# Two graph attention layers over adjacency edges with residual and normalization

A Trainium2 kernel in raw Bass, and a series of changes to it. Each change is traced through the code, then its result is given.

The kernel runs five instruction queues (SP, Pool, Scalar, Vector and Tensor) that are ordered only by counting semaphores. The Tensor queue first packs the 2048-column adjacency matrix into words in PSUM: `word_places` fills banks 0 to 3 with word numbers, and `pack_part(c)` adds the four tiles of quarter `c`. The Vector queue takes the largest words of each tile with `largest_words`, and `direct_rows` turns them into row indices and raises `directs`, on which the Pool queue gathers rows by indirect DMA. Two layers then work through eight pairs of tiles: queries, edge scores, an exponential with a running total, weighted sums, projection, residual and row normalization. A guarded block on each queue, entered through `too_many`, recomputes everything densely when the edge lists overflow.

## The inputs

The reference program's inputs, by name, type and shape:

~~~text
x: float32 [2048, 256]
adj: bool [2048, 2048]
L0_gnn_Wq: float32 [256, 256]
L0_gnn_Wk: float32 [256, 256]
L0_gnn_Wv: float32 [256, 256]
L1_gnn_Wq: float32 [256, 256]
L1_gnn_Wk: float32 [256, 256]
L1_gnn_Wv: float32 [256, 256]
~~~

## The kernel

This version passes the check below. Parts that the changes do not touch are left out, as marked.

~~~python
import concourse.bass as bass
from concourse import mybir
from contextlib import ExitStack
F32 = mybir.dt.float32
BF16 = mybir.dt.bfloat16
F16 = mybir.dt.float16
FP8 = mybir.dt.float8e4
U32 = mybir.dt.uint32
I32 = mybir.dt.int32
ALU = mybir.AluOpType
ACT = mybir.ActivationFunctionType
AX = mybir.AxisListType.X
P = 128
N = 2048
D = 256
T = N // P
H = D // P
LAYERS = 2
EPS = 1e-5
BANK = 512
TRUE_AS_FP8 = 2.0 ** -9
NO_EDGE = -(2.0 ** 100)
G = 16
NW = N // G
WT = P // G
QUARTERS = 4
QT = T // QUARTERS
HALVES = 2
HT = T // HALVES
S = 2
KG = 8
KW = S * KG
KO = 8
SLOTS = S + KO
NOBODY = -NO_EDGE / 2
CODES = 2 * KW - S
CODE0 = 127 + 7
LR = KO + 1
PAIRS = T // 2
SETUP = 4
LIST_AT = (0, 64)
CONSTS = 14
LONG = 512
FIRST_PAIRS = 3
FIRST_ROWS = 2 * P * FIRST_PAIRS
AHEAD = 12
EARLY_PAIRS = 2
SHORT = 192
def edges_and_dense(nc, x, adj, wq, wk, wv, out):
    ctx = ExitStack()
    with ctx:
        def sb(name, shape, dt=F32):
            return ctx.enter_context(nc.sbuf_tensor(name, shape, dt))
        def sem(name):
            return ctx.enter_context(nc.semaphore(name))
        x1_dram = nc.dram_tensor("x1_rows", (N, D), F32, kind="Internal").ap()
        X0 = sb("X0", [P, T, D])
        X1 = sb("X1", [P, T, D])
        X = [X0, X1, X0]
        adj_words = sb("adj_words", [P, T, N // 4], U32)
        W = sb("W", [P, LAYERS, 3, H, D])
        M = sb("M", [P, LAYERS, H, D])
# ... lines 63 to 70 left out
        edge = sb("edge", [P, 1])
        iota_w = sb("iota_w", [1, QT, NW], BF16)
        one_h = sb("one_h", [1, P], BF16)
        row = sb("row", [P, 1], I32)
        row_lo = sb("row_lo", [P, 1], I32)
        row_exp = sb("row_exp", [P, 1], I32)
        row_pow = sb("row_pow", [P, 1], I32)
        group = sb("group", [P, WT])
        pack = sb("pack", [P, WT], BF16)
        top = sb("top", [P, T, KW])
# ... lines 81 to 105 left out
        Q = sb("Q", [P, T, D])
# ... lines 107 to 111 left out
        def lent(first, width, dt=F32):
            home = list_room if dt == F32 else list_room.bitcast(dt)
            return home[:, first * HT:(first + width) * HT].rearrange("p (t k) -> p t k", t=HT)
# ... lines 115 to 150 left out
        row_top, row_neg_top, row_has, row_total, row_inv, row_scale = (
            sb(n, [P, 1]) for n in "row_top row_neg_top row_has row_total row_inv row_scale".split())
        PS = ctx.enter_context(nc.psum_tensor("PS", [P, 8, BANK], F32))
        names = """w_first w_in x_first_in x_in x_rest_in memsets consts dc packed chained directs counted off_ps off_read shifts
            dist_ready own_ready own_copied own_t_ps own_t_sb l_ps listed over_ready flag m_ps m_sb xt_ps xt_sb q_ps q_sb
            rested qe_ready e_done s_done sk_in sk_ready masked topped me_ready totalled first_in both_in p_ready a_ready
            y_ready y_sb_ready o_ready res stats spread logged rooted scaled normed normed_last x1_first x1_stored stored""".split()
        s = {n: sem(n) for n in names}
        names = """x_again no_edge_set no_edge staged xt_ps xt_sb q_ps q_sb slab scored topped neg_topped has exped
            t_ps t_act t_dve y_ps y_sb o_ps res stat moved inved scaled ln var_ready std_ready rstd_ready kept
            normed stored""".split()
        sa = {n: sem("all_" + n) for n in names}
        a_in = [sem(f"a_in{c}") for c in range(QUARTERS)]
        pause = sb("pause", [P, BANK], BF16)
        d_in = [[sem(f"d_in{t}_{k}") for k in range(S)] for t in range(T)]
        o_in = [sem(f"o_in{t}") for t in range(T)]
        block = ctx.enter_context(nc.Block())
        def too_many(eng):
            eng.wait_ge(s["flag"], 1)
            return eng.If(eng.value_load(over_i[0:1, 0:1], min_val=0, max_val=P))
        def need(eng, name, value):
            if not isinstance(value, int) or value > 0:
                eng.wait_ge(s[name] if isinstance(name, str) else name, value)
        def tile(ap, t):
            return ap[:, bass.ds(t, 1), :].rearrange("p a d -> p (a d)")
        def halves(bank):
            return PS[:, bank, :].rearrange("p (j d) -> p j d", j=2)
        def words(t, g):
            w0, w1 = ((0, FIRST_ROWS // G), (FIRST_ROWS // G, NW))[g]
            return PS[:, t // QT, t % QT * NW + w0:t % QT * NW + w1]
        def grouped(ap):
            return ap.rearrange("p t (g k) -> p t g k", g=S)
        def among(k):
            return 0 <= k < PAIRS
        def expanded(n, j):
            return PS[:, n % 2, j * D:j * D + D]
        def edge_tops(n, p):
            return PS[:, (n + last_pair(p)) % 2, 0:2]
        def summed_at(j):
            return PS[:, 4, j * D:j * D + D]
        def list_bank(h):
            return 5 - 3 * h
        def own_t_bank(c):
            return (1, 3, 6, 7)[c]
        def parts(p):
            return ((0, 1), (1, 2)) if last_pair(p) else ((0, 2),)
        def last_pair(k):
            return k == PAIRS - 1
        def projected_into(j):
            return PS[:, 5 - 2 * j, 0:D]
        QUERIES_IN = ({1: 4, 2: 5, 4: 6, 5: 7}, {0: 11, 1: 12, 2: 13, 4: 14, 5: 15})
        LATE = range(PAIRS, PAIRS + 3)
        def queries_into(z):
            return 5 if z in LATE and z % 2 == 1 else 7
        def products_done(n, j):
            if n < PAIRS or n >= PAIRS + EARLY_PAIRS:
                return 2 * S * n + S * (j + 1)
            return 2 * S * PAIRS + 2 * EARLY_PAIRS + 2 * (n - PAIRS) + j + 1
        def roots_done(n, j=1):
            return n + n // PAIRS + 1 + (1 if last_pair(n % PAIRS) and j == 1 else 0)
        def offsets_done(n):
            return (PAIRS - 2) * (n // PAIRS) + min(n % PAIRS + 1, PAIRS - 2)
        def norms_done(layer, k):
            return (T - 4) * layer + 2 * (k + 1)
        def last_norms_done(layer, t):
            return 4 * layer + t - (T - 4) + 1
        @block.sync
        def _(sp):
            def adjacency(c):
                at_q = c * QT * P // 4
                sp.dma_start(adj_words[:, :, at_q:at_q + QT * P // 4],
                             adj[:, at_q:at_q + QT * P // 4].rearrange("(t p) n -> p t n", p=P)).then_inc(a_in[c], 16)
            def rows_in(t0, t1, name):
                sp.dma_start(X0[:, t0:t1, :], x[P * t0:P * t1, :].rearrange("(t p) d -> p t d", p=P)).then_inc(s[name], 16)
            adjacency(0)
            adjacency(1)
            for i, w in enumerate((wq[0], wk[0])):
                sp.dma_start(W[:, 0, i, :, :], w.rearrange("(h p) d -> p h d", p=P)).then_inc(s["w_first"], 16)
            rows_in(0, QT, "x_first_in")
            adjacency(2)
            adjacency(3)
            rows_in(QT, HT, "x_in")
            for n, i, w in ((0, 2, wv[0]), (1, 0, wq[1]), (1, 1, wk[1]), (1, 2, wv[1])):
                sp.dma_start(W[:, n, i, :, :], w.rearrange("(h p) d -> p h d", p=P)).then_inc(s["w_in"], 16)
            rows_in(HT, T, "x_rest_in")
            for layer, rows, name in ((0, x1_dram, "x1_stored"), (1, out, "stored")):
                for k in range(PAIRS - 1):
                    if k < PAIRS - 2:
                        sp.wait_ge(s["normed"], norms_done(layer, k))
                    else:
                        sp.wait_ge(s["normed_last"], last_norms_done(layer, 2 * k + 1))
                    sp.dma_start(rows[2 * P * k:2 * P * (k + 1), :].rearrange("(t p) d -> p t d", p=P),
                                 X[layer + 1][:, 2 * k:2 * k + 2, :]).then_inc(
                                     s["x1_first" if layer == 0 and k < FIRST_PAIRS else name], 16)
                for t in (T - 2, T - 1):
                    sp.wait_ge(s["normed_last"], last_norms_done(layer, t))
                    sp.dma_start(rows[P * t:P * (t + 1), :], X[layer + 1][:, t, :]).then_inc(s[name], 16)
            sp.wait_ge(s["stored"], 16 * (PAIRS + 1))
            with too_many(sp):
                sp.dma_start(X0[:, :, :], x.rearrange("(t p) d -> p t d", p=P)).then_inc(sa["x_again"], 16)
                sp.wait_ge(sa["normed"], LAYERS * T)
                sp.dma_start(out.rearrange("(t p) d -> p t d", p=P), X[LAYERS][:, :, :]).then_inc(sa["stored"], 16)
                sp.wait_ge(sa["stored"], 16)
        @block.gpsimd
        def _(pool):
            pool.memset(group[:, :], 1.0).then_inc(s["memsets"], 1)
            pool.iota(row[:, :], pattern=[[0, 1]], base=0, channel_multiplier=1).then_inc(s["consts"], 1)
            pool.memset(ident[:, :], 0.0).then_inc(s["memsets"], 1)
            pool.memset(before[:, :], 1.0).then_inc(s["memsets"], 1)
            pool.memset(ident_h[:, :], 0.0).then_inc(s["memsets"], 1)
            pool.wait_ge(s["memsets"], 4)
            pool.affine_select(out=group[:, :], in_=group[:, :], compare_op=ALU.is_ge, fill=0.0, base=0,
                               pattern=[[-G, WT]], channel_multiplier=1).then_inc(s["memsets"], 1)
            pool.wait_ge(s["memsets"], 5)
            pool.affine_select(out=group[:, :], in_=group[:, :], compare_op=ALU.is_ge, fill=0.0, base=G - 1,
                               pattern=[[G, WT]], channel_multiplier=-1).then_inc(s["consts"], 1)
            pool.iota(iota_w[:, :, :], pattern=[[0, QT], [1, NW]], base=0, channel_multiplier=0,
                      allow_small_or_imprecise_dtypes=True).then_inc(s["consts"], 1)
            pool.memset(one_h[:, :], 1.0).then_inc(s["consts"], 1)
            pool.affine_select(out=ident[:, :], in_=ident[:, :], compare_op=ALU.not_equal, fill=1.0, base=0,
                               pattern=[[-1, P]], channel_multiplier=1).then_inc(s["consts"], 1)
            pool.affine_select(out=before[:, :], in_=before[:, :], compare_op=ALU.is_ge, fill=0.0, base=-1,
                               pattern=[[1, P]], channel_multiplier=-1).then_inc(s["consts"], 1)
            pool.memset(ones_h[:, :], 1.0).then_inc(s["consts"], 1)
            pool.affine_select(out=ident_h[:, :], in_=ident_h[:, :], compare_op=ALU.not_equal, fill=1.0, base=0,
                               pattern=[[-1, P]], channel_multiplier=1).then_inc(s["consts"], 1)
            pool.memset(ones[:, :], 1.0).then_inc(s["consts"], 1)
            pool.memset(eps[:, :], EPS).then_inc(s["consts"], 1)
            pool.memset(slots[:, :, :, SLOTS], NOBODY).then_inc(s["consts"], 1)
            pool.iota(iota_q[:, :], pattern=[[1, P]], base=0, channel_multiplier=0,
                      allow_small_or_imprecise_dtypes=True).then_inc(s["consts"], 1)
            pool.iota(iota_k[:, :], pattern=[[1, KO]], base=0, channel_multiplier=0,
                      allow_small_or_imprecise_dtypes=True).then_inc(s["consts"], 1)
            pool.iota(edge[:, :], pattern=[[0, 1]], base=0, channel_multiplier=1,
                      allow_small_or_imprecise_dtypes=True).then_inc(s["consts"], 1)
            rests = {"n": 0}
            def rest(width):
                need(pool, "rested", rests["n"])
                pool.memset(pause[:, 0:width], 0.0).then_inc(s["rested"], 1)
                rests["n"] += 1
            def direct_row(rows, t, k):
                pool.indirect_dma_start(xd[:, t, k, :], None, rows,
                                        bass.IndirectOffsetOnAxis(ap=d_row[:, t, k:k + 1], axis=0)).then_inc(d_in[t][k], 16)
            def overflow_row(rows, t):
                pool.indirect_dma_start(xo[:, t, :], None, rows,
                                        bass.IndirectOffsetOnAxis(ap=e_row[:, t:t + 1], axis=0)).then_inc(o_in[t], 16)
            def direct(rows, t, width=SHORT):
                for k in range(S):
                    direct_row(rows, t, k)
                    rest(width)
            def overflow(rows, t):
                overflow_row(rows, t)
                rest(SHORT)
            pool.wait_ge(s["directs"], 1)
            for t in range(3):
                direct(x, t, LONG)
            direct(x, 3)
            pool.wait_ge(s["directs"], 2)
            direct(x, 4)
            direct(x, 5)
            pool.wait_ge(s["listed"], 1)
            for t in range(6):
                overflow(x, t)
            for t in (6, 7):
                direct(x, t)
                overflow(x, t)
            pool.wait_ge(s["directs"], QUARTERS)
            for t in (HT, HT + 1):
                direct(x, t)
            pool.wait_ge(s["listed"], 2)
            for t in (HT, HT + 1):
                overflow(x, t)
            for t in range(HT + 2, T):
                overflow(x, t)
                direct(x, t)
            pool.wait_ge(s["x1_first"], 16 * FIRST_PAIRS)
            for t in range(AHEAD):
                pool.wait_ge(s["first_in"], 2 * (t // 2 + 1))
                direct_row(x1_dram[0:FIRST_ROWS, :], t, 0)
                rest(SHORT)
            pool.wait_ge(s["x1_stored"], 16 * (PAIRS + 1 - FIRST_PAIRS))
            for k in range(PAIRS):
                for t in (2 * k, 2 * k + 1):
                    overflow_row(x1_dram, t)
                    if k > 0:
                        rest(SHORT)
                for t in (2 * k, 2 * k + 1):
                    direct_row(x1_dram, t, 1)
                    if k > 0:
                        rest(SHORT)
                    if t >= AHEAD:
                        direct_row(x1_dram, t, 0)
                        rest(SHORT)
            with too_many(pool):
                pool.memset(no_edge_ident[:, :], 0.0).then_inc(sa["no_edge_set"], 1)
                pool.wait_ge(sa["no_edge_set"], 1)
                pool.affine_select(out=no_edge_ident[:, :], in_=no_edge_ident[:, :], compare_op=ALU.not_equal,
                                   fill=NO_EDGE / TRUE_AS_FP8, base=0, pattern=[[-1, P]],
                                   channel_multiplier=1).then_inc(sa["no_edge"], 1)
                for layer in range(LAYERS):
                    if layer == 0:
                        pool.wait_ge(sa["x_again"], 16)
                    else:
                        pool.wait_ge(sa["normed"], layer * T)
                    with pool.Fori(0, T) as t:
# ... lines 356 to 361 left out
        def _(act):
            def weights(n, bank, into, nth):
                act.wait_ge(s["m_ps"], nth)
                act.activation(into[:, n, :, :], PS[:, bank, :].rearrange("p (h d) -> p h d", h=H), ACT.Copy).then_inc(s["m_sb"], 1)
            act.preload_act_table_set("natural_log_exp_and_others")
            def rows_turned(z):
                act.wait_ge(s["xt_ps"], z + 1)
                act.activation(xt[:, z % 2, :, :, :], PS[:, 6, :].rearrange("p (j h n) -> p j h n", j=2, h=H),
                               ACT.Copy).then_inc(s["xt_sb"], 1)
            def queries(z):
                k = z % PAIRS
                act.wait_ge(s["q_ps"], z + 1)
                if z >= PAIRS:
                    act.wait_ge(s["s_done"], 2 * S * (k + 1))
                act.activation(Q[:, 2 * k:2 * k + 2, :], halves(queries_into(z)), ACT.Copy).then_inc(s["q_sb"], 1)
            def distances(h):
                act.wait_ge(s["shifts"], h + 1)
                need(act, "own_ready", HT * h)
                for t in range(HT * h, HT * h + HT):
                    act.activation(dist[:, t % HT, :], iota_q[:, :], ACT.Abs, bias=shift[:, t:t + 1]).then_inc(s["dist_ready"], 1)
            def own_copied(h):
                act.wait_ge(s["own_ready"], HT * (h + 1))
                act.activation(own[:, HT * h:HT * h + HT, :], own_h[:, HT * h:HT * h + HT, :],
                               ACT.Copy).then_inc(s["own_copied"], 1)
            def own_turned(c):
                act.wait_ge(s["own_t_ps"], c + 1)
                act.activation(own_t[:, QT * c:QT * c + QT, :], PS[:, own_t_bank(c), :].rearrange("p (t q) -> p t q", t=QT),
                               ACT.Copy).then_inc(s["own_t_sb"], 1)
            weights(0, 4, M, 1)
            rows_turned(0)
            rows_turned(1)
            queries(0)
            distances(0)
            queries(1)
            own_copied(0)
            rows_turned(2)
            own_turned(0)
            queries(2)
            own_turned(1)
            rows_turned(3)
            distances(1)
            queries(3)
            weights(1, 4, M, 2)
            def exponents(layer, p, a, b):
                n = layer * PAIRS + p
                act.wait_ge(s["topped"], 2 * n + b)
                need(act, "both_in", 2 * (n - 1))
                for j in range(a, b):
                    t = 2 * p + j
                    act.activation(exps[:, n % 2, j, :], slots[:, n % 2, j, :], ACT.Exp, bias=neg_top[:, n % 2, j:j + 1],
                                   scale=-1.0, accum_out=total[:, t:t + 1]).then_inc(s["totalled"], 1)
            def first_rows(layer, p, a, b):
                n = layer * PAIRS + p
                act.wait_ge(s["totalled"], 2 * n + b)
                for j in range(a, b):
                    act.activation(first_row[:, n % 2, j, :], xd[:, 2 * p + j, 0, :], ACT.Copy,
                                   scale=exps[:, n % 2, j, 0:1]).then_inc(s["first_in"], 1)
            def overflow_weights(layer, p, a, b):
                n = layer * PAIRS + p
                act.wait_ge(s["me_ready"], 2 * n + b)
                for j in range(a, b):
                    act.activation(prob[:, n % 2, j:j + 1], edge_tops(n, p)[:, j:j + 1], ACT.Exp,
                                   bias=edge_score[:, n % 2, j:j + 1]).then_inc(s["p_ready"], 1)
                act.wait_ge(s["p_ready"], 2 * n + b)
                need(act, "y_ready", 2 * (n - 1))
                for j in range(a, b):
                    act.activation(weight[:, n % 2, j, :], own_t[:, 2 * p + j, :], ACT.Copy,
                                   scale=prob[:, n % 2, j:j + 1]).then_inc(s["a_ready"], 1)
            def summed(layer, p, a, b):
                n = layer * PAIRS + p
                act.wait_ge(s["y_ready"], 2 * n + b)
                need(act, "o_ready", 2 * (n - 1))
                if last_pair(p):
                    act.activation(y_sb[:, n % 2, a, :, :], summed_at(a).rearrange("p (h n) -> p h n", h=H),
                                   ACT.Copy).then_inc(s["y_sb_ready"], 1)
                else:
                    act.activation(y_sb[:, n % 2, :, :, :], PS[:, 4, :].rearrange("p (j h n) -> p j h n", j=2, h=H),
                                   ACT.Copy).then_inc(s["y_sb_ready"], 2)
# ... lines 440 to 451 left out
            def normal(layer, p):
                n = layer * PAIRS + p
                act.wait_ge(s["scaled"], offsets_done(n))
                for j in range(2):
                    xn = X[layer + 1][:, 2 * p + j, :]
                    act.activation(xn, xn, ACT.Identity, bias=off_mean[:, n % 2, j:j + 1],
                                   scale=root[:, n % 2, j:j + 1]).then_inc(s["normed"], 1)
# ... lines 459 to 525 left out
        def _(dve):
            chains = {"c": 0, "inv": {}}
            def chain(op):
                op.then_inc(s["chained"], 1)
                chains["c"] += 1
                return chains["c"]
            def chained(nth=None):
                dve.wait_ge(s["chained"], nth or chains["c"])
# ... lines 534 to 545 left out
                dve.reciprocal(rstd[:, :], std[:, :]).then_inc(s["rstd_ready"], 1)
                dve.wait_ge(s["rstd_ready"], layer + 1)
            dve.memset(started[:, 0:1], 0.0).then_inc(s["res"], 1)
            dve.wait_ge(s["consts"], 2)
            chain(dve.tensor_scalar(row_lo[:, :], row[:, :], G - 1, None, ALU.bitwise_and))
            chained()
            chain(dve.tensor_scalar(row_exp[:, :], row_lo[:, :], 127 + 9 + 7, None, ALU.add))
            chained()
            chain(dve.tensor_scalar(row_pow[:, :], row_exp[:, :], 23, None, ALU.logical_shift_left))
            chained()
            dve.tensor_scalar(pack[:, :], group[:, :], row_pow[:, :].bitcast(F32), None, ALU.mult).then_inc(s["dc"], 1)
            def largest_words(c):
                dve.wait_ge(s["packed"], c + 1)
                for t in range(QT * c, QT * c + QT):
                    for g in range(S):
                        chain(dve.max(top[:, t, KG * g:KG * g + KG], words(t, g)))
            def direct_rows(c, upto):
                tiles = slice(QT * c, QT * upto)
                n = QT * (upto - c)
                largest = grouped(top[:, tiles, :])[:, :, :, 0]
                chained()
                chain(dve.tensor_copy(d_u[:, 0:n, :], largest))
                chained()
                chain(dve.tensor_scalar(d_w[:, 0:n, :], d_u[:, 0:n, :], NW - 1, None, ALU.bitwise_and))
                chain(dve.tensor_scalar(d_e[:, 0:n, :], largest.bitcast(U32), 23, None, ALU.logical_shift_right))
                chained()
                chain(dve.scalar_tensor_tensor(out=d_code[:, 0:n, :], in0=d_w[:, 0:n, :], scalar=float(G), in1=d_e[:, 0:n, :],
                                               op0=ALU.mult, op1=ALU.add))
                chained()
                dve.tensor_scalar(d_row[:, tiles, :], d_code[:, 0:n, :], float(CODE0), 0.0, ALU.subtract,
                                  ALU.max).then_inc(s["directs"], upto - c)
                chain(dve.tensor_scalar(d_none[:, tiles, :], largest, float(NW), -NO_EDGE, ALU.is_lt, ALU.mult))
            def overflow_codes(h):
                tiles = slice(HT * h, HT * h + HT)
# ... lines 580 to 584 left out
                chained()
                chain(dve.tensor_scalar(word_w, word_u, NW - 1, None, ALU.bitwise_and))
                chain(dve.tensor_tensor(rest, key, first_p, ALU.subtract))
                chained()
                chain(dve.scalar_tensor_tensor(out=code1, in0=word_w, scalar=float(G), in1=first_e, op0=ALU.mult, op1=ALU.add))
                chain(dve.tensor_scalar(second_e, rest.bitcast(U32), 23, None, ALU.logical_shift_right))
                chain(dve.tensor_scalar(second_p.bitcast(U32), rest.bitcast(U32), 0x7F800000, None, ALU.bitwise_and))
                chained()
# ... lines 593 to 609 left out
            def query_lists(h):
                tiles = slice(HT * h, HT * h + HT)
                for t in range(HT):
                    chain(dve.max(nbr[:, HT * h + t, :], codes[:, t, :]))
                chained()
                chain(dve.tensor_scalar(per_query[:, tiles, 0:KO], nbr[:, tiles, :], float(CODE0), None, ALU.subtract))
                chain(dve.tensor_scalar(no_slot[:, tiles, :], nbr[:, tiles, :], 0.0, -NO_EDGE, ALU.is_equal, ALU.mult))
            def starts(h):
                tiles = slice(HT * h, HT * h + HT)
                at_o = LIST_AT[h]
                dve.wait_ge(s["off_ps"], h + 1)
                chained()
                dve.tensor_tensor(shift[:, tiles], start_half[:, tiles], PS[:, list_bank(h), at_o:at_o + HT],
                                  ALU.subtract).then_inc(s["shifts"], 1)
                chain(dve.tensor_copy(per_query[:, tiles, KO], PS[:, list_bank(h), at_o:at_o + HT]))
                chained()
                dve.reduce_max(count[:, h:h + 1], PS[:, list_bank(h), at_o + HT:at_o + 2 * HT], axis=AX).then_inc(s["off_read"], 1)
            def ownership(h):
                tiles = slice(HT * h, HT * h + HT)
                dve.wait_ge(s["dist_ready"], HT * (h + 1))
                dve.tensor_tensor(own_h[:, tiles, :], dist[:, :, :], half[:, tiles, None].to_broadcast([P, HT, P]),
                                  ALU.is_lt).then_inc(s["own_ready"], HT)
            def what_edges_get(h):
# ... lines 633 to 645 left out
                dve.tensor_scalar(e_row[:, tiles], code_e[:, :], 0.0, None, ALU.max).then_inc(s["listed"], 1)
            dve.wait_ge(s["consts"], CONSTS)
            largest_words(0)
            direct_rows(0, 1)
# ... lines 650 to 697 left out
            def edge_scores(layer, p, a, b):
                n = layer * PAIRS + p
                dve.wait_ge(s["e_done"], 2 * n + b)
                dve.scalar_tensor_tensor(
                    out=score_k[:, n % 2, a:b, :], in0=k_hot[:, 2 * p + a:2 * p + b, :], scalar=-1.0,
                    in1=edge_score[:, n % 2, a:b, None].to_broadcast([P, b - a, KO]), op0=ALU.mult,
                    op1=ALU.mult).then_inc(s["sk_in"], b - a)
            def slot_scores(layer, p, a, b):
                n = layer * PAIRS + p
                dve.wait_ge(s["sk_ready"], 2 * n + b)
                if layer == 1 and p == 5:
                    dve.tensor_copy(over_i[:, :], PS[:, 2, 2 * KO:2 * KO + 1]).then_inc(s["flag"], 1)
                dve.tensor_tensor(slots[:, n % 2, a:b, S:SLOTS], PS[:, 2, a * KO:b * KO].rearrange("p (j k) -> p j k", j=b - a),
                                  no_slot[:, 2 * p + a:2 * p + b, :], ALU.add).then_inc(s["masked"], b - a)
            def tops(layer, p, a, b):
                n = layer * PAIRS + p
                dve.wait_ge(s["masked"], 2 * n + b)
                dve.wait_ge(s["s_done"], products_done(n, b - 1))
                dve.tensor_reduce(out=neg_top[:, n % 2, a:b], in_=slots[:, n % 2, a:b, :], axis=AX,
                                  op=ALU.min).then_inc(s["topped"], b - a)
            def both(layer, p, j):
                n = layer * PAIRS + p
                need(dve, "y_ready", 2 * (n - 1))
                dve.wait_ge(s["first_in"], 2 * n + j + 1)
                dve.scalar_tensor_tensor(out=both_rows[:, n % 2, j, :], in0=xd[:, 2 * p + j, 1, :], scalar=exps[:, n % 2, j, 1:2],
                                         in1=first_row[:, n % 2, j, :], op0=ALU.mult, op1=ALU.add).then_inc(s["both_in"], 1)
            def inverses(layer, p, a, b):
                n = layer * PAIRS + p
                dve.wait_ge(s["totalled"], 2 * n + b)
                last = chain(dve.reciprocal(inv[:, 2 * p + a:2 * p + b], total[:, 2 * p + a:2 * p + b]))
                for j in range(a, b):
                    chains["inv"][2 * n + j] = last
            def residual(layer, p, j):
                n = layer * PAIRS + p
                t = 2 * p + j
                dve.wait_ge(s["o_ready"], 2 * n + j + 1)
                chained(chains["inv"][2 * n + j])
                dve.scalar_tensor_tensor(out=X[layer + 1][:, t, :], in0=projected_into(j), scalar=inv[:, t:t + 1],
                                         in1=X[layer][:, t, :], op0=ALU.mult, op1=ALU.add).then_inc(s["res"], 1)
            def row_stats(layer, p, j):
                n = layer * PAIRS + p
                dve.wait_ge(s["res"], 2 * n + j + 2)
                dve.bn_stats(bn_pair[:, n % 2, j, :], X[layer + 1][:, 2 * p + j, :]).then_inc(s["stats"], 1)
            def moments_of(layer, p, a=0, b=2):
                n = layer * PAIRS + p
                dve.wait_ge(s["stats"], 2 * n + b)
                if n >= 2:
                    dve.wait_ge(s["rooted"], roots_done(n - 2))
                for j in range(a, b):
                    dve.bn_aggr(moment[:, n % 2, j, :], bn_pair[:, n % 2, j, :]).then_inc(s["spread"], 1)
            def mean_offsets(layer, p):
                n = layer * PAIRS + p
                dve.wait_ge(s["rooted"], roots_done(n))
                if n in (PAIRS, PAIRS + 1):
                    dve.wait_ge(s["normed"], norms_done(0, PAIRS - 3))
                elif n >= 2:
                    dve.wait_ge(s["normed"], norms_done((n - 2) // PAIRS, (n - 2) % PAIRS))
                dve.scalar_tensor_tensor(out=off_mean[:, n % 2, :], in0=moment[:, n % 2, :, 0], scalar=-1.0,
                                         in1=root[:, n % 2, :], op0=ALU.mult, op1=ALU.mult).then_inc(s["scaled"], 1)
            def late_norm(layer, k, j):
                n = layer * PAIRS + k
                xn = X[layer + 1][:, 2 * k + j, :]
                dve.wait_ge(s["rooted"], roots_done(n, j))
                dve.tensor_scalar(xn, xn, moment[:, n % 2, j, 0:1], root[:, n % 2, j:j + 1], ALU.subtract,
                                  ALU.mult).then_inc(s["normed_last"], 1)
# ... lines 763 to 836 left out
            with too_many(dve):
                for c, n in enumerate(("xt_ps", "xt_sb", "res", "kept")):
                    dve.memset(started[:, 2 + c:3 + c], 0.0).then_inc(sa[n], 1)
                for layer in range(LAYERS):
# ... lines 841 to 868 left out
                    with dve.Fori(0, T) as t:
                        xn = tile(X[layer + 1], t)
                        dve.tensor_scalar(xn, xn, mean[:, bass.ds(t, 1)], rstd[:, bass.ds(t, 1)],
                                          ALU.subtract, ALU.mult).then_inc(sa["normed"], 1)
        @block.tensor
        def _(pe):
            def product(n, bank):
                for h in range(H):
                    for e in range(H):
                        last = nc.tensor.matmul(PS[:, bank, h * D:h * D + D], W[:, n, 0, e, h * P:h * P + P], W[:, n, 1, e, :],
                                                start=(e == 0), stop=(e == H - 1))
                last.then_inc(s["m_ps"], 1)
            def turned(n, bank):
                for h in range(H):
                    for e in range(H):
                        last = nc.tensor.transpose(PS[:, bank, h * D + e * P:h * D + e * P + P],
                                                   W[:, n, 2, e, h * P:h * P + P], ident[:, :])
                last.then_inc(s["m_ps"], 1)
            def word_places(c):
                nc.tensor.matmul(PS[:, c, :], one_h[:, :], iota_w[:, :, :].rearrange("o t w -> o (t w)"), start=True, stop=False,
                                 skip_group_check=True)
            def pack_part(c):
                pe.wait_ge(a_in[c], 16)
                for t in range(QT * c, QT * c + QT):
                    for i in range(T):
                        at_w = t % QT * NW + i * WT
                        last = nc.tensor.matmul(PS[:, c, at_w:at_w + WT],
                                                adj_words[:, i, t * (P // 4):(t + 1) * (P // 4)].bitcast(FP8), pack[:, :],
                                                start=False, stop=True, skip_group_check=True)
                last.then_inc(s["packed"], 1)
            def transposes(z):
                need(pe, "xt_sb", z)
                if z == 6:
                    pe.wait_ge(s["own_t_sb"], 3)
                rows = X[z // PAIRS]
                k = z % PAIRS
                if z >= PAIRS:
                    if k < PAIRS - 2:
                        pe.wait_ge(s["normed"], norms_done(0, k))
                    else:
                        pe.wait_ge(s["normed_last"], last_norms_done(0, 2 * k + 1))
                for j in range(2):
                    for h in range(H):
                        at_h = j * D + h * P
                        last = nc.tensor.transpose(PS[:, 6, at_h:at_h + P], rows[:, 2 * k + j, h * P:h * P + P], ident[:, :])
                last.then_inc(s["xt_ps"], 1)
            def queries(z):
                pe.wait_ge(s["xt_sb"], z + 1)
                need(pe, "q_sb", z)
                if z == 6:
                    pe.wait_ge(s["own_t_sb"], 4)
                if z == LATE.start:
                    pe.wait_ge(s["m_sb"], 2)
                if queries_into(z) == 5:
                    pe.wait_ge(s["res"], 2 * PAIRS)
                for j in range(2):
                    for h in range(H):
                        last = nc.tensor.matmul(PS[:, queries_into(z), j * D:j * D + D], xt[:, z % 2, j, h, :], M[:, z // PAIRS, h, :],
                                                start=(h == 0), stop=(h == H - 1))
                last.then_inc(s["q_ps"], 1)
            def offsets(h):
                tiles = slice(HT * h, HT * h + HT)
                at_o = LIST_AT[h]
                pe.wait_ge(s["counted"], h + 1)
                nc.tensor.matmul(PS[:, list_bank(h), at_o:at_o + HT], before[:, :], n_over[:, tiles], start=True, stop=True)
                nc.tensor.matmul(PS[:, list_bank(h), at_o + HT:at_o + 2 * HT], ones_h[:, :], n_over[:, tiles], start=True,
                                 stop=True).then_inc(s["off_ps"], 1)
            def lists(h):
                pe.wait_ge(s["off_read"], h + 1)
                for t in range(HT * h, HT * h + HT):
                    at_l = LIST_AT[h] + 2 * HT + t % HT * LR
                    pe.wait_ge(s["own_ready"], t + 1)
                    last = nc.tensor.matmul(PS[:, list_bank(h), at_l:at_l + LR], own_h[:, t, :], per_query[:, t, :],
                                            start=True, stop=True)
                last.then_inc(s["l_ps"], 1)
            def own_turns(c):
                for t in range(QT * c, QT * c + QT):
                    at_q = t % QT * P
                    last = nc.tensor.matmul(PS[:, own_t_bank(c), at_q:at_q + P], own_h[:, t, :], ident_h[:, :], start=True,
                                            stop=True)
                last.then_inc(s["own_t_ps"], 1)
            def busy(count):
                for i in range(count):
                    nc.tensor.matmul(PS[:, 6, 0:P], ident_h[:, :], before[:, :], start=True, stop=True)
            pe.wait_ge(s["consts"], CONSTS)
            for c in range(QUARTERS):
                word_places(c)
            pe.wait_ge(s["dc"], 1)
            pack_part(0)
            busy(2)
            pack_part(1)
            pe.wait_ge(s["w_first"], 32)
            product(0, 4)
            pe.wait_ge(s["x_first_in"], 16)
            transposes(0)
            transposes(1)
            pe.wait_ge(s["m_sb"], 1)
            queries(0)
            offsets(0)
            pack_part(2)
            queries(1)
            pack_part(3)
            lists(0)
            pe.wait_ge(s["x_in"], 16)
            transposes(2)
            def expand(layer, p):
                n = layer * PAIRS + p
                if layer == 0 and 2 * p % HT == 0:
                    pe.wait_ge(s["own_copied"], 2 * p // HT + 1)
                pe.wait_ge(s["q_sb"], n + 1)
                need(pe, "p_ready", 2 * n if p == 0 else 2 * (n - 1))
                for j in range(2):
                    last = nc.tensor.matmul(expanded(n, j), own[:, 2 * p + j, :], Q[:, 2 * p + j, :], start=True, stop=True)
                last.then_inc(s["qe_ready"], 1)
            def scatter(layer, p, a, b):
                n = layer * PAIRS + p
                need(pe, "masked", 2 * n + a)
                if layer == 0 and p == 0:
                    pe.wait_ge(s["off_read"], 2)
                if layer == 0 and p == 2:
# ... lines 989 to 1001 left out
            def tops_of_edges(layer, p, a, b):
                n = layer * PAIRS + p
                pe.wait_ge(s["topped"], 2 * n + b)
                if last_pair(p):
                    need(pe, "p_ready", 2 * n + a)
                for j in range(a, b):
                    last = nc.tensor.matmul(edge_tops(n, p)[:, j:j + 1], own[:, 2 * p + j, :], neg_top[:, n % 2, j:j + 1],
                                            start=True, stop=True)
                last.then_inc(s["me_ready"], b - a)
            def sums(layer, p, j):
                n = layer * PAIRS + p
                t = 2 * p + j
                need(pe, "y_sb_ready", 2 * n)
                pe.wait_ge(s["both_in"], 2 * n + j + 1)
                pe.wait_ge(s["a_ready"], 2 * n + j + 1)
                y = summed_at(j)
                for h in range(H):
                    nc.tensor.matmul(y[:, h * P:h * P + P], both_rows[:, n % 2, j, h * P:h * P + P], ident[:, :],
                                     is_transpose=True, start=True, stop=False)
                    last = nc.tensor.matmul(y[:, h * P:h * P + P], xo[:, t, h * P:h * P + P], weight[:, n % 2, j, :],
                                            start=False, stop=True)
                last.then_inc(s["y_ready"], 1)
            def projected(layer, p, j):
                n = layer * PAIRS + p
                pe.wait_ge(s["y_sb_ready"], 2 * n + j + 1)
                need(pe, "res", 2 * n + j)
                if n == 0:
                    pe.wait_ge(s["m_sb"], 4)
                for h in range(H):
                    last = nc.tensor.matmul(projected_into(j), y_sb[:, n % 2, j, h, :], WvT[:, layer, h, :],
                                            start=(h == 0), stop=(h == H - 1))
                last.then_inc(s["o_ready"], 1)
            pe.wait_ge(s["directs"], HALVES)
            expand(0, 0)
            own_turns(0)
            queries(2)
            pe.wait_ge(s["directs"], QUARTERS)
            own_turns(1)
            transposes(3)
            offsets(1)
            queries(3)
            pe.wait_ge(s["w_in"], 64)
            product(1, 4)
            pe.wait_ge(s["own_t_sb"], 2)
            scatter(0, 0, 0, 2)
            tops_of_edges(0, 0, 0, 2)
            pe.wait_ge(s["listed"], 1)
            turned(0, 5)
            turned(1, 3)
# ... lines 1051 to 1152 left out
def kernel(**inputs):
# ... lines 1154 to 1158 left out
    for name, value in inputs.items():
# ... lines 1160 to 1163 left out
        ap[name] = nc.dram_tensor(f"in_{name}", a.shape, mybir.dt.from_np(a.dtype), kind="ExternalInput").ap()
    out = nc.dram_tensor("out", (N, D), F32, kind="ExternalOutput").ap()
# ... lines 1166 to 1169 left out
~~~

## The check

Each version is built for the chip and then run in the instruction-level simulator with its race detector on. The run must end, and the outputs must be finite and agree with the reference within bounds. A version can fail by a data race (a PSUM bank conflict among them), a semaphore race, a deadlock, NaN or inf, wrong values, a read of memory that it has not written, or a refusal by the build. The simulator fills memory that was never written with NaN and refuses most reads of bytes that still belong to an earlier tile.

## Change 1, to the kernel above

~~~diff
--- before.py
+++ after.py
@@ -43,9 +43,9 @@
 LONG = 512
 FIRST_PAIRS = 3
 FIRST_ROWS = 2 * P * FIRST_PAIRS
-AHEAD = 12
+AHEAD = 10
 EARLY_PAIRS = 2
-SHORT = 192
+SHORT = 320
 def edges_and_dense(nc, x, adj, wq, wk, wv, out):
     ctx = ExitStack()
     with ctx:
@@ -160,7 +160,7 @@
             t_ps t_act t_dve y_ps y_sb o_ps res stat moved inved scaled ln var_ready std_ready rstd_ready kept
             normed stored""".split()
         sa = {n: sem("all_" + n) for n in names}
-        a_in = [sem(f"a_in{c}") for c in range(QUARTERS)]
+        a_in = [[sem(f"a_in{c}_{h}") for h in range(HALVES)] for c in range(QUARTERS)]
         pause = sb("pause", [P, BANK], BF16)
         d_in = [[sem(f"d_in{t}_{k}") for k in range(S)] for t in range(T)]
         o_in = [sem(f"o_in{t}") for t in range(T)]
@@ -218,8 +218,10 @@
         def _(sp):
             def adjacency(c):
                 at_q = c * QT * P // 4
-                sp.dma_start(adj_words[:, :, at_q:at_q + QT * P // 4],
-                             adj[:, at_q:at_q + QT * P // 4].rearrange("(t p) n -> p t n", p=P)).then_inc(a_in[c], 16)
+                for h in range(HALVES):
+                    sp.dma_start(adj_words[:, HT * h:HT * h + HT, at_q:at_q + QT * P // 4],
+                                 adj[HT * P * h:HT * P * (h + 1), at_q:at_q + QT * P // 4].rearrange(
+                                     "(t p) n -> p t n", p=P)).then_inc(a_in[c][h], 16)
             def rows_in(t0, t1, name):
                 sp.dma_start(X0[:, t0:t1, :], x[P * t0:P * t1, :].rearrange("(t p) d -> p t d", p=P)).then_inc(s[name], 16)
             adjacency(0)
@@ -320,9 +322,14 @@
             pool.wait_ge(s["listed"], 2)
             for t in (HT, HT + 1):
                 overflow(x, t)
-            for t in range(HT + 2, T):
+            for t in range(HT + 2, T - 2):
                 overflow(x, t)
                 direct(x, t)
+            for t in (T - 2, T - 1):
+                overflow_row(x, t)
+                for k in range(S):
+                    direct_row(x, t, k)
+            rest(LONG)
             pool.wait_ge(s["x1_first"], 16 * FIRST_PAIRS)
             for t in range(AHEAD):
                 pool.wait_ge(s["first_in"], 2 * (t // 2 + 1))
@@ -330,17 +337,19 @@
                 rest(SHORT)
             pool.wait_ge(s["x1_stored"], 16 * (PAIRS + 1 - FIRST_PAIRS))
             for k in range(PAIRS):
+                paced = 0 < k < PAIRS - 1
                 for t in (2 * k, 2 * k + 1):
                     overflow_row(x1_dram, t)
-                    if k > 0:
+                    if paced:
                         rest(SHORT)
                 for t in (2 * k, 2 * k + 1):
                     direct_row(x1_dram, t, 1)
-                    if k > 0:
+                    if paced:
                         rest(SHORT)
                     if t >= AHEAD:
                         direct_row(x1_dram, t, 0)
-                        rest(SHORT)
+                        if paced:
+                            rest(SHORT)
             with too_many(pool):
                 pool.memset(no_edge_ident[:, :], 0.0).then_inc(sa["no_edge_set"], 1)
                 pool.wait_ge(sa["no_edge_set"], 1)
@@ -555,8 +564,8 @@
             chained()
             dve.tensor_scalar(pack[:, :], group[:, :], row_pow[:, :].bitcast(F32), None, ALU.mult).then_inc(s["dc"], 1)
             def largest_words(c):
-                dve.wait_ge(s["packed"], c + 1)
                 for t in range(QT * c, QT * c + QT):
+                    dve.wait_ge(s["packed"], t + 1)
                     for g in range(S):
                         chain(dve.max(top[:, t, KG * g:KG * g + KG], words(t, g)))
             def direct_rows(c, upto):
@@ -888,14 +897,16 @@
                 nc.tensor.matmul(PS[:, c, :], one_h[:, :], iota_w[:, :, :].rearrange("o t w -> o (t w)"), start=True, stop=False,
                                  skip_group_check=True)
             def pack_part(c):
-                pe.wait_ge(a_in[c], 16)
-                for t in range(QT * c, QT * c + QT):
-                    for i in range(T):
-                        at_w = t % QT * NW + i * WT
-                        last = nc.tensor.matmul(PS[:, c, at_w:at_w + WT],
-                                                adj_words[:, i, t * (P // 4):(t + 1) * (P // 4)].bitcast(FP8), pack[:, :],
-                                                start=False, stop=True, skip_group_check=True)
-                last.then_inc(s["packed"], 1)
+                for h in range(HALVES):
+                    pe.wait_ge(a_in[c][h], 16)
+                    for t in range(QT * c, QT * c + QT):
+                        for i in range(HT * h, HT * h + HT):
+                            at_w = t % QT * NW + i * WT
+                            last = nc.tensor.matmul(PS[:, c, at_w:at_w + WT],
+                                                    adj_words[:, i, t * (P // 4):(t + 1) * (P // 4)].bitcast(FP8), pack[:, :],
+                                                    start=False, stop=True, skip_group_check=True)
+                        if h == HALVES - 1:
+                            last.then_inc(s["packed"], 1)
             def transposes(z):
                 need(pe, "xt_sb", z)
                 if z == 6:
~~~

The adjacency load and `pack_part` are split into row halves with separate `a_in` semaphores, `packed` counts tiles, `largest_words` waits per tile, and the gather pacing on the Pool queue changes. Two things are to be checked: whether each wait on `a_in[c][h]` covers the rows of `adj_words` read after it, and whether `largest_words` reads a `PS` bank only while `pack_part` is not writing it.

Each DMA of `adjacency(c)` fills `adj_words[:, HT * h:HT * h + HT, ...]` over words 128c to 128c+127 and adds 16 to its own `a_in[c][h]`. `pack_part` waits for 16 on that semaphore, then reads `i` from 8h to 8h+7 and, for its four tiles, the same 128 words. One DMA feeds each semaphore, so the full 16 means those rows have landed. This place holds.

The words of quarter 0 still lie in `PS` bank 0. In the second row half the Tensor queue runs 8 matmuls for tile 0, raises `packed` to 1, and goes on with 24 more for tiles 1 to 3 in that bank. `largest_words(0)` now waits only for `t + 1`, which is 1, and then `dve.max` reads `words(0, 0)`, columns 0 to 47 of bank 0. Nothing orders this read against those 24 writes. The columns differ, but the Trainium skill's page "PSUM — Partial Sum Buffer" says that two engines on one bank and quadrant collide whatever the addresses. The Vector read races with the Tensor writes.

Verdict: it fails with a data race.

Result: the version failed with a data race.

~~~text
PsumBankConflict: PSUM bank conflict (core 0): DVE READ(PS) and the earlier PE WRITE(PS) both use PSUM bank 0, partitions 0-31, and nothing orders them: the earlier instruction is PE instruction #68 and engine DVE is only synchronized with PE instructions through #44. Two engines may not access one 2048-byte PSUM bank within the same 32-partition quadrant at the same time, reads included and whether or not their bytes overlap (here partitions 0-127 on PE and 0-127 on DVE): the bank is one single-ported RAM per partition and the hardware does not arbitrate. On trn2 the NEFF runs to completion and NRT reports TRAINIUM_NC_ERROR_TYPE_PSUM_COLLISION (NRT_EXEC_COMPLETED_WITH_ERR, code 1004), a colliding read can return corrupted data and a colliding Activation or DVE write is mostly dropped; measured for every pairing of a PE write, an Activation read or write and a DVE read or write in one block, clean across quadrants and across banks. Order the two with a semaphore wait, or put them on different banks. (neuron-cc's scheduler fences such pairs, in a pass concourse does not run; Tile serializes the accesses to each PSUM bank.)
[cut]
~~~

## Change 2, to the kernel above

~~~diff
--- before.py
+++ after.py
@@ -950,7 +950,7 @@
             def busy(count):
                 for i in range(count):
                     nc.tensor.matmul(PS[:, 6, 0:P], ident_h[:, :], before[:, :], start=True, stop=True)
-            pe.wait_ge(s["consts"], CONSTS)
+            pe.wait_ge(s["consts"], 4)
             for c in range(QUARTERS):
                 word_places(c)
             pe.wait_ge(s["dc"], 1)
~~~

The Tensor queue's opening wait on `consts` is lowered from `CONSTS` to 4, and no other wait is added. Two things are to be checked: whether `iota_w` and `one_h` are complete for `word_places` once `consts` reaches 4, and whether `ident_h`, `before` and `ident` are ordered before `busy` and the later matmuls that read them.

Pool raises `consts` in this order: `row`, `group`, `iota_w`, `one_h`, `ident`, `before`, `ones_h`, `ident_h`, then six more, 14 in all. By the Trainium skill's page "GPSIMD Engine Reference" an instruction completes only when all eight cores have finished it, and each core takes its instructions in order. A count of 4 therefore means that `iota_w` and `one_h` are written, and `word_places` reads nothing else from Pool.

`busy(2)` multiplies `ident_h[:, :]` with `before[:, :]`. The final write of `before` is increment 6, an `affine_select`, and that of `ident_h` is increment 8. Between the opening wait and `busy` the Tensor queue waits only for `dc` and `a_in[0]`. The Vector instruction that raises `dc` itself waited for `consts` at 2, and `a_in[0]` comes from a DMA. Neither covers increment 6, so the read of `before` can overlap its `affine_select`.

`ident_h` is equally unordered in the same matmul. `ident`, increment 5, is also unordered in `transposes(0)`, but that stands later on the queue, so `busy` races first.

Verdict: it fails with a data race.

Result: the version failed with a data race.

~~~text
RaceCondition: Single-core race (core 0)
READ(before) without proper synchronization with prior op WRITE(before) which is Pool instruction #16, but this READ is only synchronized with Pool instructions through #14.
Prior Instruction I-135 :  PL TensorScalarAffineSelect out=[dt.float16@before_set:[[128, 128], [1, 128]]] in=[R[Pool_zero], dt.float16@before_set:[[128, 128], [1, 128]]] base=-1 pattern=[[1, 128]] channel_multiplier=-1 compare_op=AluOpType.is_ge fill_value=nan  update:S[consts]++1
Current Instruction I-2632 :  PE Matmult out=[dt.float32@PS_set+3072:[[4096, 128], [1, 128]]] in=[dt.float16@before_set:[[128, 128], [1, 128]], dt.float16@ident_h_set:[[128, 128], [1, 128]]] start_tensor_calc=True stop_tensor_calc=True tile_size=(128, 128) tile_position=(0, 0) 
~~~

## Change 3, to the kernel above

This one passes the check and is taken as given; later changes start from it.

~~~diff
--- before.py
+++ after.py
@@ -43,9 +43,9 @@
 LONG = 512
 FIRST_PAIRS = 3
 FIRST_ROWS = 2 * P * FIRST_PAIRS
-AHEAD = 12
+AHEAD = 10
 EARLY_PAIRS = 2
-SHORT = 192
+SHORT = 320
 def edges_and_dense(nc, x, adj, wq, wk, wv, out):
     ctx = ExitStack()
     with ctx:
@@ -160,7 +160,7 @@
             t_ps t_act t_dve y_ps y_sb o_ps res stat moved inved scaled ln var_ready std_ready rstd_ready kept
             normed stored""".split()
         sa = {n: sem("all_" + n) for n in names}
-        a_in = [sem(f"a_in{c}") for c in range(QUARTERS)]
+        a_in = [[sem(f"a_in{c}_{h}") for h in range(HALVES)] for c in range(QUARTERS)]
         pause = sb("pause", [P, BANK], BF16)
         d_in = [[sem(f"d_in{t}_{k}") for k in range(S)] for t in range(T)]
         o_in = [sem(f"o_in{t}") for t in range(T)]
@@ -175,9 +175,13 @@
             return ap[:, bass.ds(t, 1), :].rearrange("p a d -> p (a d)")
         def halves(bank):
             return PS[:, bank, :].rearrange("p (j d) -> p j d", j=2)
+        def packed_at(t):
+            c, j = t // QT, t % QT
+            return c % 2 * 2 + j // 2, (c // 2 * 2 + j % 2) * NW
         def words(t, g):
             w0, w1 = ((0, FIRST_ROWS // G), (FIRST_ROWS // G, NW))[g]
-            return PS[:, t // QT, t % QT * NW + w0:t % QT * NW + w1]
+            bank, at_w = packed_at(t)
+            return PS[:, bank, at_w + w0:at_w + w1]
         def grouped(ap):
             return ap.rearrange("p t (g k) -> p t g k", g=S)
         def among(k):
@@ -218,8 +222,10 @@
         def _(sp):
             def adjacency(c):
                 at_q = c * QT * P // 4
-                sp.dma_start(adj_words[:, :, at_q:at_q + QT * P // 4],
-                             adj[:, at_q:at_q + QT * P // 4].rearrange("(t p) n -> p t n", p=P)).then_inc(a_in[c], 16)
+                for h in range(HALVES):
+                    sp.dma_start(adj_words[:, HT * h:HT * h + HT, at_q:at_q + QT * P // 4],
+                                 adj[HT * P * h:HT * P * (h + 1), at_q:at_q + QT * P // 4].rearrange(
+                                     "(t p) n -> p t n", p=P)).then_inc(a_in[c][h], 16)
             def rows_in(t0, t1, name):
                 sp.dma_start(X0[:, t0:t1, :], x[P * t0:P * t1, :].rearrange("(t p) d -> p t d", p=P)).then_inc(s[name], 16)
             adjacency(0)
@@ -320,9 +326,14 @@
             pool.wait_ge(s["listed"], 2)
             for t in (HT, HT + 1):
                 overflow(x, t)
-            for t in range(HT + 2, T):
+            for t in range(HT + 2, T - 2):
                 overflow(x, t)
                 direct(x, t)
+            for t in (T - 2, T - 1):
+                overflow_row(x, t)
+                for k in range(S):
+                    direct_row(x, t, k)
+            rest(LONG)
             pool.wait_ge(s["x1_first"], 16 * FIRST_PAIRS)
             for t in range(AHEAD):
                 pool.wait_ge(s["first_in"], 2 * (t // 2 + 1))
@@ -330,17 +341,19 @@
                 rest(SHORT)
             pool.wait_ge(s["x1_stored"], 16 * (PAIRS + 1 - FIRST_PAIRS))
             for k in range(PAIRS):
+                paced = 0 < k < PAIRS - 1
                 for t in (2 * k, 2 * k + 1):
                     overflow_row(x1_dram, t)
-                    if k > 0:
+                    if paced:
                         rest(SHORT)
                 for t in (2 * k, 2 * k + 1):
                     direct_row(x1_dram, t, 1)
-                    if k > 0:
+                    if paced:
                         rest(SHORT)
                     if t >= AHEAD:
                         direct_row(x1_dram, t, 0)
-                        rest(SHORT)
+                        if paced:
+                            rest(SHORT)
             with too_many(pool):
                 pool.memset(no_edge_ident[:, :], 0.0).then_inc(sa["no_edge_set"], 1)
                 pool.wait_ge(sa["no_edge_set"], 1)
@@ -395,8 +408,8 @@
             queries(1)
             own_copied(0)
             rows_turned(2)
+            queries(2)
             own_turned(0)
-            queries(2)
             own_turned(1)
             rows_turned(3)
             distances(1)
@@ -555,8 +568,8 @@
             chained()
             dve.tensor_scalar(pack[:, :], group[:, :], row_pow[:, :].bitcast(F32), None, ALU.mult).then_inc(s["dc"], 1)
             def largest_words(c):
-                dve.wait_ge(s["packed"], c + 1)
                 for t in range(QT * c, QT * c + QT):
+                    dve.wait_ge(s["packed"], t // 2 + 1)
                     for g in range(S):
                         chain(dve.max(top[:, t, KG * g:KG * g + KG], words(t, g)))
             def direct_rows(c, upto):
@@ -888,14 +901,16 @@
                 nc.tensor.matmul(PS[:, c, :], one_h[:, :], iota_w[:, :, :].rearrange("o t w -> o (t w)"), start=True, stop=False,
                                  skip_group_check=True)
             def pack_part(c):
-                pe.wait_ge(a_in[c], 16)
-                for t in range(QT * c, QT * c + QT):
-                    for i in range(T):
-                        at_w = t % QT * NW + i * WT
-                        last = nc.tensor.matmul(PS[:, c, at_w:at_w + WT],
-                                                adj_words[:, i, t * (P // 4):(t + 1) * (P // 4)].bitcast(FP8), pack[:, :],
-                                                start=False, stop=True, skip_group_check=True)
-                last.then_inc(s["packed"], 1)
+                for h in range(HALVES):
+                    pe.wait_ge(a_in[c][h], 16)
+                    for t in range(QT * c, QT * c + QT):
+                        bank, at_w = packed_at(t)
+                        for i in range(HT * h, HT * h + HT):
+                            last = nc.tensor.matmul(PS[:, bank, at_w + i * WT:at_w + (i + 1) * WT],
+                                                    adj_words[:, i, t * (P // 4):(t + 1) * (P // 4)].bitcast(FP8), pack[:, :],
+                                                    start=False, stop=True, skip_group_check=True)
+                        if h == HALVES - 1 and t % 2 == 1:
+                            last.then_inc(s["packed"], 1)
             def transposes(z):
                 need(pe, "xt_sb", z)
                 if z == 6:
@@ -1031,11 +1046,10 @@
                     last = nc.tensor.matmul(projected_into(j), y_sb[:, n % 2, j, h, :], WvT[:, layer, h, :],
                                             start=(h == 0), stop=(h == H - 1))
                 last.then_inc(s["o_ready"], 1)
-            pe.wait_ge(s["directs"], HALVES)
+            queries(2)
+            pe.wait_ge(s["directs"], QUARTERS)
             expand(0, 0)
             own_turns(0)
-            queries(2)
-            pe.wait_ge(s["directs"], QUARTERS)
             own_turns(1)
             transposes(3)
             offsets(1)
~~~

## Change 4, on top of change 3

~~~diff
--- before.py
+++ after.py
@@ -901,6 +901,7 @@
                 nc.tensor.matmul(PS[:, c, :], one_h[:, :], iota_w[:, :, :].rearrange("o t w -> o (t w)"), start=True, stop=False,
                                  skip_group_check=True)
             def pack_part(c):
+                need(pe, "directs", c - 1)
                 for h in range(HALVES):
                     pe.wait_ge(a_in[c][h], 16)
                     for t in range(QT * c, QT * c + QT):
@@ -965,7 +966,7 @@
             def busy(count):
                 for i in range(count):
                     nc.tensor.matmul(PS[:, 6, 0:P], ident_h[:, :], before[:, :], start=True, stop=True)
-            pe.wait_ge(s["consts"], CONSTS)
+            pe.wait_ge(s["consts"], 4)
             for c in range(QUARTERS):
                 word_places(c)
             pe.wait_ge(s["dc"], 1)
@@ -1046,10 +1047,11 @@
                     last = nc.tensor.matmul(projected_into(j), y_sb[:, n % 2, j, h, :], WvT[:, layer, h, :],
                                             start=(h == 0), stop=(h == H - 1))
                 last.then_inc(s["o_ready"], 1)
+            pe.wait_ge(s["directs"], HALVES)
+            expand(0, 0)
+            own_turns(0)
             queries(2)
             pe.wait_ge(s["directs"], QUARTERS)
-            expand(0, 0)
-            own_turns(0)
             own_turns(1)
             transposes(3)
             offsets(1)
~~~

`pack_part` gains a wait on `directs`, the opening `consts` wait drops to 4, and `expand(0, 0)` and `own_turns(0)` return to follow a wait for `HALVES`. Two things are to be checked: whether `ident_h` and `before` are complete when `busy` reads them, and whether the banks that `expand(0, 0)` and `own_turns(0)` write hold no packed words still to be read.

`before` gets its last write as the sixth increment of `consts`, and `ident_h` as the eighth. The Tensor queue now opens with a wait for 4, which covers `row`, `group`, `iota_w` and `one_h`. Up to `busy(2)` it then waits for `dc`, raised by a Vector instruction that needed `consts` at 2, and for `a_in[0][0]` and `a_in[0][1]`, raised by DMAs. In `pack_part(0)` the new `need(pe, "directs", c - 1)` has the value -1 and emits no wait. So the first matmul of `busy` reads `before` while Pool's `affine_select` may still be writing it: a data race, with `ident_h` open in the same instruction.

`expand(0, 0)` writes `PS` bank 0, columns 0 to 511, with `start=True`, and `own_turns(0)` writes bank 1. By `packed_at`, tiles 8 and 9 lie in bank 0 from column 256, and tiles 10 and 11 in bank 1. The wait for `HALVES` by itself covers quarters 0 and 1 only. Both stand far behind `busy` on the queue, so the race on `before` is met first.

Verdict: it fails with a data race.

Result: the version failed with a data race.

~~~text
RaceCondition: Single-core race (core 0)
READ(before) without proper synchronization with prior op WRITE(before) which is Pool instruction #16, but this READ is only synchronized with Pool instructions through #14.
Prior Instruction I-139 :  PL TensorScalarAffineSelect out=[dt.float16@before_set:[[128, 128], [1, 128]]] in=[R[Pool_zero], dt.float16@before_set:[[128, 128], [1, 128]]] base=-1 pattern=[[1, 128]] channel_multiplier=-1 compare_op=AluOpType.is_ge fill_value=nan  update:S[consts]++1
Current Instruction I-2625 :  PE Matmult out=[dt.float32@PS_set+3072:[[4096, 128], [1, 128]]] in=[dt.float16@before_set:[[128, 128], [1, 128]], dt.float16@ident_h_set:[[128, 128], [1, 128]]] start_tensor_calc=True stop_tensor_calc=True tile_size=(128, 128) tile_position=(0, 0) 
~~~

## Change 5, on top of change 3

~~~diff
--- before.py
+++ after.py
@@ -43,9 +43,9 @@
 LONG = 512
 FIRST_PAIRS = 3
 FIRST_ROWS = 2 * P * FIRST_PAIRS
-AHEAD = 10
+AHEAD = 12
 EARLY_PAIRS = 2
-SHORT = 320
+SHORT = 192
 def edges_and_dense(nc, x, adj, wq, wk, wv, out):
     ctx = ExitStack()
     with ctx:
@@ -901,6 +901,7 @@
                 nc.tensor.matmul(PS[:, c, :], one_h[:, :], iota_w[:, :, :].rearrange("o t w -> o (t w)"), start=True, stop=False,
                                  skip_group_check=True)
             def pack_part(c):
+                need(pe, "directs", c - 1)
                 for h in range(HALVES):
                     pe.wait_ge(a_in[c][h], 16)
                     for t in range(QT * c, QT * c + QT):
@@ -965,11 +966,12 @@
             def busy(count):
                 for i in range(count):
                     nc.tensor.matmul(PS[:, 6, 0:P], ident_h[:, :], before[:, :], start=True, stop=True)
-            pe.wait_ge(s["consts"], CONSTS)
+            pe.wait_ge(s["consts"], 4)
             for c in range(QUARTERS):
                 word_places(c)
             pe.wait_ge(s["dc"], 1)
             pack_part(0)
+            pe.wait_ge(s["consts"], CONSTS)
             busy(2)
             pack_part(1)
             pe.wait_ge(s["w_first"], 32)
~~~

`pack_part` gains a wait for `directs` to reach `c - 1`, the `consts` wait is split into 4 at the start and `CONSTS` before `busy`, and `AHEAD` and `SHORT` return to 12 and 192. Two things are to be checked: whether that `directs` count orders all reads of a bank before its reuse, and whether instructions ahead of the `CONSTS` wait read only constants that are complete.

By `packed_at`, tiles 0 to 3 and 8 to 11 share banks 0 and 1, and tiles 4 to 7 and 12 to 15 share banks 2 and 3. Each `dve.max` of `largest_words` adds to `chained`, and `direct_rows` begins with `chained()`, which waits for all of them before it adds `upto - c` to `directs`. `pack_part(2)` waits for 1: the 8 reads of tiles 0 to 3 are complete. `pack_part(3)` waits for 2, which needs the call covering quarter 1, so the reads of tiles 4 to 7 are complete. The printed lines show no circle in these waits: `direct_rows(0, 1)` stands right after `largest_words(0)`, which needs `pack_part(0)` alone, and `pack_part(1)`, which quarter 1 needs, precedes both waits. `expand(0, 0)`, the `own_turns` calls and `offsets(1)` follow the wait for `QUARTERS`, after every packed word is read.

Ahead of the `CONSTS` wait stand `word_places` and `pack_part(0)`. The first reads `one_h` and `iota_w`, increments 4 and 3 of `consts`, which Pool completes in order. The second reads `adj_words` after `a_in` and `pack` after `dc`. `busy(2)`, the Tensor queue's first reader of `before` and `ident_h`, follows the wait for all 14. `AHEAD` and `SHORT` have the values of the first kernel again, and each early gather into `xd[:, t, 0, :]` still waits for `first_in` at `2 * (t // 2 + 1)`, which counts its pair's `first_rows`. Both places hold.

Verdict: it passes the check.

Result: the version passed the check.
